# A change to a kernel

A Trainium2 kernel in raw Bass. Each change is traced through the code before it is run; then its result is given, and at the end why.

## The inputs

From the reference program:

~~~python
kernel_name = 'mk_gnn_resnorm_d4_gnn_r64_a272b0'
~~~

The reference program's inputs, by name, type and shape:

~~~text
x: float32 [100000, 48]
src: int32 [50000]
dst: int32 [50000]
edge_attr_48: float32 [50000, 48]
edge_type_8: int32 [50000]
edge_weight: float32 [50000]
edge_weight1: float32 [50000, 1]
L0_gnn_eps: float32 [1]
L2_gnn_weight1: float32 [8, 48, 48]
L2_gnn_weight2: float32 [8, 48, 48]
L2_gnn_bias1: float32 [48]
L2_gnn_bias2: float32 [48]
L3_gnn_theta_w: float32 [48, 48]
L3_gnn_theta_b: float32 [48]
L3_gnn_phi_w: float32 [48, 48]
L3_gnn_phi_b: float32 [48]
~~~

## The kernel

This version passes the check below. Parts that the changes do not touch are left out, as marked.

~~~python
import concourse.bass as bass
from concourse import mybir
from contextlib import ExitStack
F32, I32, F16, BF16 = mybir.dt.float32, mybir.dt.int32, mybir.dt.float16, mybir.dt.bfloat16
ALU, ACT, AX = mybir.AluOpType, mybir.ActivationFunctionType, mybir.AxisListType
N, E, F, R = 100000, 50000, 48, 8
P, T = 128, 4
GE = P * T
U = 4
LU = (4, 4, 2)
NG = -(-E // (GE * U)) * U
NT = NG // U
EP = NG * GE
NC = (NG + 2) * T
RC = R * F // P
# ... lines 16 to 21 stand in the diff
MAIN = HP // 16 * 16
assert HP * LINE == N and ROWS * CHUNKS == LINE and CHUNKS % U == 0
NW = 3 * F + 3
# ... lines 25 to 34 stand in the diff
TW, PW, MW = 4 * F + 1, 2 * F + 1, 2 * F + 3
# ... lines 36 to 40 left out
def wait(eng, sem, value):
    if not isinstance(value, int) or value > 0:
        eng.wait_ge(sem, value)
class Chain:
    def __init__(self, eng, sem, per):
        self.eng, self.sem, self.per = eng, sem, per
    def turn(self, n):
        self.base, self.count = n * self.per, 0
# ... lines 49 to 60 left out
    def sem(self, name):
        self.made.append(self.enter_context(self.nc.semaphore(name)))
        return self.made[-1]
# ... lines 64 to 67 left out
                def _(sp):
                    for s in self.made:
                        sp.sem_clear(s)
# ... lines 71 to 73 left out
def gnn(nc, a, out):
    ctx = ExitStack()
    with ctx:
        def sb(name, shape, dt=F32):
            return ctx.enter_context(nc.sbuf_tensor(name, shape, dt))
        def pair(name, shape, dt=F32):
            return [sb(f"{name}{b}", shape, dt) for b in range(2)]
        def sem(name):
            return ctx.enter_context(nc.semaphore(name))
# ... lines 83 to 89 left out
        lone_rows = edges[0:EP * PW].rearrange("(e w) -> e w", w=PW)
# ... lines 91 to 97 left out
        parent_rows = dram("parent_rows", (EP + 2 * GE, PW))
        first_sum = dram("first_sum", (EP, F))
        deep_sum = [dram(f"deep_sum{k}", (EP + 1, F)) for k in range(2)]
        layer = {k: dram(f"layer{k}", (OFF + EP + 1, F)) for k in (2, 3)}
        lists = dram("lists", (15, LW))
        onehot = dram("onehot", (R + 1, EP))
        onehot_list = dram("onehot_list", (R, EP))
# ... lines 105 to 111 left out
        w1 = sb("w1", [RK, R * F])
# ... lines 113 to 115 left out
        pm = sb("pm", [F, F])
        pmt = sb("pmt", [RK, XL])
# ... lines 118 to 121 left out
        bm = sb("bm", [P, 1])
        lneps = sb("lneps", [P, 1])
        eps100 = sb("eps100", [P, 1])
        zrow = sb("zrow", [1, TW])
        less = sb("less", [1, 1])
        iota1 = sb("iota1", [P, GE])
        far = sb("far", [P, T])
        src = sb("src", [P, NC], I32)
        outf = sb("outf", [P, NC])
        real = sb("real", [P, NC])
        w9 = sb("w9", [P, NC])
# ... lines 133 to 138 stand in the diff
            return table[bass.ds(g * GE + base, GE), :].rearrange("(p t) f -> p (t f)", t=T)
        def cells(table, g, base, c0, c1):
            return table[bass.ds(g * GE + base, GE), c0:c1].rearrange("(p t) f -> p t f", t=T)
# ... lines 142 to 145 left out
        pe_turn, pool_turn, sp_turn = sem("pe_turn"), sem("pool_turn"), sem("sp_turn")
        def slots(name, shape, dt=F32, n=U, scope=ctx):
            return [scope.enter_context(nc.sbuf_tensor(f"{name}{s}", shape, dt)) for s in range(n)]
        ib = slots("ib", [P, 2 * T], I32)
# ... lines 150 to 152 left out
        bank = [ctx.enter_context(nc.psum_tensor(f"bank{b}", [P, GE], F32)) for b in range(8)]
# ... lines 154 to 157 left out
        def loops(u):
            def turns(eng, body, n=NG // u):
                for i in range(2):
                    for s in range(u):
                        body(i, s)
                with eng.Fori(2, n) as i:
                    for s in range(u):
                        body(i, s)
            def turns_of(eng, k):
                return eng.value_load(count[k][0:1, 0:1], min_val=0, max_val=NG // u - 3) + 3
# ... lines 168 to 172 left out
            def part(work, i, s, k, end=None):
                if (end is not None and k <= end) or (end is None and not begun(i, s, k)):
                    return
                work(*back(i, s, k))
            def drained(eng, body, depth, n=NG // u):
                turns(eng, body, n)
                for j in range(depth):
                    body(n + j // u, j % u, j)
            return turns, turns_of, back, begun, part, drained
        turns, turns_of, back, begun, part, drained = loops(U)
        def flat(rows_sb):
            return rows_sb[:, :, :].rearrange("p t f -> p (t f)")
        def to_columns(dst_ps, rows_sb, w=F, c0=0):
            for t in range(T):
                last = nc.tensor.transpose(slot(dst_ps[0:w, :], t), rows_sb[:, t, c0:c0 + w], ident[:, :])
            return last
# ... lines 189 to 224 left out
        def fr(name, shape, dt=F32):
            return front.enter_context(nc.sbuf_tensor(name, shape, dt))
# ... lines 227 to 229 left out
        def fr(name, shape, dt=F32):
            return counting.enter_context(nc.sbuf_tensor(name, shape, dt))
# ... lines 232 to 236 left out
        with ExitStack() as scope:
            def sc(name, shape, dt=F32):
                return scope.enter_context(nc.sbuf_tensor(name, shape, dt))
# ... lines 240 to 248 left out
            s_kind, s_hot, s_w1, s_pm, s_const, s_col, s_chain, s_ei, s_keep, s_rows, s_ends, s_first, s_carry = (
# ... lines 250 to 255 left out
            with nc.Block() as block:
                @block.sync
                def _(sp):
                    for t, n in cols:
                        sp.dma_start(t[:, :], a[n]).then_inc(s_col, 16)
                    sp.dma_start(dr[:, :], a["dst_row"][1:EP + 1].rearrange("(g e) -> g e", e=GE)).then_inc(s_col, 16)
                    sp.dma_start(dn[:, :], a["dst_row"][2:EP + 2].rearrange("(g e) -> g e", e=GE)).then_inc(s_col, 16)
                    sp.dma_start(dp[:, :], a["dst_row"][0:EP].rearrange("(g e) -> g e", e=GE)).then_inc(s_col, 16)
                    sp.dma_start(kind[:, :], a["type_row"].rearrange("(g e) -> g e", e=GE)).then_inc(s_kind, 16)
                    for t, n in consts:
# ... lines 266 to 272 stand in the diff
                    sp.dma_start(pmt[RK - 1:RK, RS:XL], a["below"]).then_inc(s_const, 16)
                    for t, n in wide_consts:
                        sp.dma_start(t[:, :], a[n].partition_broadcast(P)).then_inc(s_const, 16)
# ... lines 276 to 278 left out
                    sp.dma_start(firsts[0][0:1, 0:NG], line_first[0].rearrange("(o g) -> o g", o=1)).then_inc(s_first, 16)
                    sp.wait_ge(s_ends, 2)
                    sp.dma_start(line_first[1].rearrange("(o g) -> o g", o=1), firsts[1][0:1, 1:NG + 1]).then_inc(s_carry, 16)
# ... lines 282 to 286 left out
                    sp.wait_ge(s_hot, 1)
# ... lines 288 to 294 stand in the diff
                    sp.wait_ge(s_first, 32)
                    sp.wait_ge(s_carry, 32)
                @block.gpsimd
                def _(pool):
                    nc.gpsimd.iota(at_i[:, :], pattern=[[1, GE]], base=1, channel_multiplier=GE).then_inc(s_ei, 1)
                    nc.gpsimd.iota(steps_i[:, :], pattern=[[1, LINE]], base=0, channel_multiplier=0).then_inc(s_ei, 1)
                    nc.gpsimd.iota(ei[:, :], pattern=[[GE, NG + 2], [1, T]], base=1, channel_multiplier=T).then_inc(s_ei, 1)
                    nc.gpsimd.iota(one_i[:, :], pattern=[[1, GE]], base=1, channel_multiplier=0).then_inc(s_ei, 1)
                @block.vector
                def _(dve):
# ... lines 305 to 366 left out
                    dve.wait_ge(s_const, 16 * (len(consts) + len(wide_consts) + 6))
# ... lines 368 to 375 left out
                    nc.vector.tensor_tensor(pm[:, :], phi[:, :], theta[:, :], ALU.subtract).then_inc(s_pm, 1)
                    dve.wait_ge(s_carry, 32)
# ... lines 378 to 383 stand in the diff
                nc.gpsimd.indirect_dma_start(
                    out=xdst[:, k * F:(k + 1) * F], out_offset=None, in_=a["x"],
                    in_offset=bass.IndirectOffsetOnAxis(ap=dstc[:, k:k + 1], axis=0)).then_inc(done, 16)
        with Scope(nc) as scope:
            def sc(name, shape, dt=F32):
                return scope.enter_context(nc.sbuf_tensor(name, shape, dt))
            zeros = sc("zeros", [P, ZW])
            flat_lists = lists.rearrange("k l -> (k l)").rearrange("(q l) -> q l", l=LZ)
# ... lines 392 to 401 left out
            s_zeros, s_fill, s_list, s_ends, s_endc, s_mark, s_hots, s_count, s_upto, s_below, s_fin, s_turn = (
                scope.sem(f"h_{n}") for n in ("zeros", "fill", "list", "ends", "endc", "mark", "hots", "count", "upto",
                                              "below", "fin", "turn"))
            with nc.Block() as block:
                @block.sync
                def _(sp):
# ... lines 408 to 411 left out
                    for z in deep_sum:
                        sp.dma_start(z[EP:EP + 1, :], zrow[:, 0:F]).then_inc(s_fill, 16)
                    sp.dma_start(run_rows[0:1, :], zrow[:, :]).then_inc(s_fill, 16)
                    sp.dma_start(upper_rows[0:1, :], zrow[:, 0:PW]).then_inc(s_fill, 16)
                    sp.dma_start(edges[EP * PW:(EP + 1) * PW].rearrange("(o w) -> o w", o=1), zrow[:, 0:PW]).then_inc(s_fill, 16)
                    for z in layer.values():
                        sp.dma_start(z[EP:OFF + 1, :].rearrange("(o e) w -> o (e w)", o=1), zrow[:, 0:2 * F]).then_inc(s_fill, 16)
# ... lines 419 to 428 stand in the diff
                        g = i * 2 + b
                        wait(act, s_hots, g - 1)
                        nc.scalar.copy(marks[b][:, :], col(line_at, g)).then_inc(s_mark, 1)
# ... lines 432 to 434 left out
                    with act.Fori(2, NG // 2) as i:
# ... lines 436 to 438 left out
                    nc.scalar.copy(fixed[:, 0:NG * T * 5].rearrange("p (c w) -> p c w", w=5)[:, :, 0], run_end_c[:, :]).then_inc(s_fixed, 1)
# ... lines 440 to 502 left out
        with Scope(nc) as scope:
            def sc(name, shape, dt=F32):
                return scope.enter_context(nc.sbuf_tensor(name, shape, dt))
            wt = [sc(f"wt{s}", [HP, ROWS, NW]) for s in range(U)]
            nx = [sc(f"nx{s}", [HP, ROWS, F]) for s in range(U)]
            no, nd, nq = ([sc(f"{n}{b}", [HP, ROWS, F]) for b in range(2)] for n in ("no", "nd", "nq"))
# ... lines 509 to 515 stand in the diff
                scope.sem(f"n_{n}") for n in ("c1", "c2", "q1", "q2", "v1", "v2", "v3", "v4", "s1", "s2", "s3", "s4", "x3", "o",
                                              "pc", "xc", "a1", "a3", "a4", "a6", "a7"))
# ... lines 518 to 522 left out
            with nc.Block() as block:
# ... lines 524 to 534 left out
                    def body(i, s, end=None):
                        part(store, i, s, 1, end)
# ... lines 537 to 542 left out
                def _(act):
# ... lines 544 to 560 left out
                    def ends_of(i, s):
                        nc.scalar.copy(wt[s][:, :, NW - 2:NW], node_pos[:, bass.ds((i * U + s) * ROWS, ROWS), :]).then_inc(s_pc, 1)
# ... lines 563 to 571 left out
                        part(lambda *at: square(*at, s_c2, s_q2), i, s, 3, end)
# ... lines 573 to 579 stand in the diff
                def _(dve):
# ... lines 581 to 630 left out
                    def body(i, s, end=None):
                        part(center, i, s, 0, end)
                        part(sum3, i, s, 1, end)
                        part(sum1, i, s, 0, end)
                        part(third, i, s, 1, end)
                        part(second, i, s, 0, end)
                        part(fourth_of, i, s, 1, end)
                        part(second_rows, i, s, 0, end)
                    drained(dve, body, 1, turns_n)
        front.close()
        with Scope(nc) as scope:
            def st(name, w, n=2):
                return slots(name, [P, T, w], n=n, scope=scope)
# ... lines 644 to 651 left out
            wl, em, eu, er, es, place = (
                scope.enter_context(nc.sbuf_tensor(n, [P, T], F32)) for n in ("wl", "em", "eu", "er", "es", "place"))
            psT, psR, psC = bank[0:2], [wide(z, MW) for z in bank[2:4]], bank[4:6]
# ... lines 655 to 686 left out
                    def body(i, s, end=None):
                        part(load, i, s, 0, end)
                        part(store, i, s, 4, end)
                        part(store_list, i, s, 6, end)
# ... lines 691 to 738 left out
                    def body(i, s, end=None):
                        part(relued, i, s, 0, end)
                        part(from_rows, i, s, 1, end)
                        part(run_std, i, s, 1, end)
                        part(unpack, i, s, 3, end)
# ... lines 744 to 781 left out
                    def body(i, s, end=None):
                        part(columns, i, s, 0, end)
                        part(pack_up, i, s, 2, end)
                        part(sums, i, s, 0, end)
# ... lines 786 to 845 left out
        def preparation(k, scope):
            def lt(name):
                return scope.enter_context(nc.sbuf_tensor(f"{name}{k}", [NG, GE], F32))
# ... lines 849 to 853 left out
        def prepare_moves(q, k, made, key_row, out_row):
# ... lines 855 to 862 left out
            if k == 0:
                q.dma_start(lines_of(list_keep[k][1:2, :]), pen[:, :]).then_inc(s_out, 16)
                for r in range(R):
                    q.wait_ge(s_hot, r + 2)
                    q.dma_start(lines_of(onehot_list[r:r + 1, :]), hot[r][:, :]).then_inc(s_out, 16)
            q.wait_ge(s_end, 3)
            q.dma_start(lines_of(lists[out_row:out_row + 1, 1:1 + EP]), after[:, :]).then_inc(s_out, 16)
        def prepare_end(q, k, made):
            q.wait_ge(made[3][2], 16 * (2 if k else 3 + R))
        def prepare_lines(dve, k, made):
            (now, before, after, keep, pen, kind), hot, (total, extra), (s_in, s_total, s_out, s_cnt, s_keep, s_end, s_hot) = made
            dve.wait_ge(s_total, 16)
            nc.vector.tensor_scalar(extra[:, :], total[:, :], float(GE * LU[k] - 1 - 3 * GE * LU[k]), 0.0, ALU.add, ALU.max).then_inc(s_cnt, 1)
# ... lines 876 to 882 stand in the diff
            nc.vector.tensor_scalar(pen[:, :], keep[:, :], 1.0, LOW, ALU.subtract, ALU.mult).then_inc(s_keep, 1)
            nc.vector.tensor_tensor(after[:, :], after[:, :], now[:, :], ALU.is_equal).then_inc(s_end, 1)
            if k == 0:
                nc.vector.tensor_scalar(now[:, :], now[:, :], 1.0, None, ALU.subtract).then_inc(s_hot, 1)
                for r in range(R):
# ... lines 888 to 890 left out
            nc.vector.scalar_tensor_tensor(out=after[:, :], in0=after[:, :], scalar=FAR, in1=now[:, :], op0=ALU.mult, op1=ALU.max).then_inc(s_end, 1)
# ... lines 892 to 896 left out
                    def _(sp):
                        prepare_moves(sp, k, made, key_row, out_row)
                        prepare_end(sp, k, made)
                    @block.vector
                    def _(dve):
                        prepare_lines(dve, k, made)
        with Scope(nc) as scope:
            def st(name, w, n=2):
# ... lines 905 to 911 stand in the diff
            xT = slots("bxT", [RK, GE], scope=scope)
            nb, kp = slots("nb", [F, GE], scope=scope), slots("kp", [XL, GE], scope=scope)
            hm = [slots(f"hm{b}", [P, GE], n=RC, scope=scope) for b in range(2)]
            mw, sc, dT = (slots(n, [w, GE], n=2, scope=scope) for n, w in (("mw", F), ("sc", XL), ("dT", RS)))
            big = {k: sets(("by", "bd", "bq"), [P, T, F], k) for k in (2, 3, 4)}
            few = {k: sets(("bm", "bu", "br", "bs"), [P, T], k) for k in (2, 3, 4)}
            psT, psH, psM, psR, psD = bank[0], bank[2:5], bank[5], wide(bank[6], P), bank[7]
            psTh = wide(bank[7], F)
            s_xa, s_ls, s_oh, s_nb, s_kb, s_kp, s_x2w, s_x3w, s_rtw = (
                [scope.sem(f"b_{n}{s}") for s in range(U)] for n in (
                    "xa", "ls", "oh", "nb", "kb", "kp", "x2w", "x3w", "rtw"))
            s_o = [sem(f"b_o{s}") for s in range(U)]
            parent_no, parent = slots("parent_no", [P, T], scope=scope), st("parent", PW, U)
            s_pg = [sem(f"b_pg{s}") for s in range(U)]
            s_pn, s_pw = ([scope.sem(f"b_{n}{s}") for s in range(U)] for n in ("pn", "pw"))
            s_pi = scope.sem("b_pi")
            (s_ones, s_cols, s_xT, s_h, s_h1, s_m, s_mw, s_scan2, s_scan3, s_rows, s_rc, s_rb, s_d, s_dT, s_th,
# ... lines 929 to 937 stand in the diff
                def _(sp):
                    sp.wait_ge(s_ones, 1)
                    def load(i, s):
                        g = i * U + s
# ... lines 942 to 952 stand in the diff
                        sp.dma_start(kb[s][0:F, :], edge_keep[0:1, bass.ds(g * GE, GE)].to_broadcast([F, GE])).then_inc(s_kb[s], 16)
                        wait(sp, s_scan3, g - U + 1)
                        sp.dma_start(kp[s][RS:XL, :], edge_keep[1:2, bass.ds(g * GE, GE)].to_broadcast([F, GE])).then_inc(s_kp[s], 16)
                    def store_x2(i, s):
                        g = i * U + s
                        sp.wait_ge(s_x2, g + 1)
                        sp.dma_start(rows(layer[2], g, OFF + 1), flat(x2d[s])).then_inc(s_x2w[s], 16)
                    def store_rt(i, s):
# ... lines 961 to 963 left out
                        sp.dma_start(cells(run_rows, g, 1, PW, TW), rt[s][:, :, :]).then_inc(s_rtw[s], 16)
                    def store_x3(i, s):
                        g = i * U + s
# ... lines 967 to 996 stand in the diff
                    def square(k, i, s):
# ... lines 998 to 1004 left out
                    def copy_x(i, s):
# ... lines 1006 to 1012 stand in the diff
                        wait(act, s_th, g - 1)
                        nc.scalar.copy(dT[b][0:F, :], psD[0:F, :]).then_inc(s_dT, 1)
                    def hidden(i, s):
                        g, b = i * U + s, s % 2
                        wait(act, s_m, g - 1)
                        for q in range(RC):
                            act.wait_ge(s_h, RC * g + q + 1)
                            nc.scalar.activation(hm[b][q][:, :], psH[q][:, :], ACT.Relu, bias=bias1[:, q:q + 1]).then_inc(s_h1, 1)
                    def copy_rows(i, s):
# ... lines 1022 to 1024 left out
                        wait(act, s_rtw[s], 16 * i)
                        nc.scalar.copy(rt[s][:, :, F:2 * F], psR[:, :, RS:XL]).then_inc(s_rc, 1)
                    def number(i, s):
# ... lines 1028 to 1036 stand in the diff
                        part(hidden, i, s, 0, end)
# ... lines 1038 to 1040 left out
                        part(lambda *at: root(4, *at), i, s, 3, end)
# ... lines 1042 to 1048 stand in the diff
                    bound = pool.to_reg(N - 1)
                    def scatter(i, s):
# ... lines 1051 to 1057 left out
                    def fetch(i, s):
                        pool.wait_ge(s_pi, i * U + s + 1)
                        wait(pool, s_pw[s], 16 * i)
# ... lines 1061 to 1080 stand in the diff
                        wait(pe, s_mw, g)
                        wait(pe, s_scan3, g)
                        pe.sem_inc(pe_turn, 1)
                        nc.tensor.matmul(psM[0:XL, :], pmt[:, :], xT[s][:, :], start=True, stop=False)
                        for q in range(RC):
                            last = nc.tensor.matmul(psM[0:XL, :], w2[:, q, :], hm[b][q][:, :], start=False, stop=q == RC - 1)
# ... lines 1087 to 1108 left out
                    def sums(i, s):
# ... lines 1110 to 1114 left out
                        to_rows(psR, sc[b], XL).then_inc(s_rows, 1)
                    def body(i, s, end=None):
                        part(columns, i, s, 0, end)
                        part(second, i, s, 1, end)
                        part(cols_d, i, s, 3, end)
                        part(first, i, s, 0, end)
                        part(own, i, s, 3, end)
                        part(sums, i, s, 1, end)
                    pe.wait_ge(s_ones, 1)
                    drained(pe, body, 3)
# ... lines 1125 to 1133 stand in the diff
                    last.then_inc(s_ones, 1)
                    prepare_lines(dve, 0, first_list)
# ... lines 1136 to 1237 left out
                    def _(sp):
                        for z in tables:
                            sp.dma_start(z[0:1, :], zrow[:, 0:z.shape[1]]).then_inc(s_row, 16)
                        sp.wait_ge(s_row, 16 * len(tables))
                    @block.vector
                    def _(dve):
                        for z in clear:
                            nc.vector.memset(z[:, :], 0)
        def level(k, table):
# ... lines 1247 to 1252 left out
            with Scope(nc) as scope:
                def st(name, w, n=2):
                    return slots(f"l{k}_{name}", [P, T, w], n=n, scope=scope)
# ... lines 1256 to 1270 left out
                place, pf, pg = (scope.enter_context(nc.sbuf_tensor(f"l{k}_{n}", [P, T], F32)) for n in ("place", "pf", "pg"))
# ... lines 1272 to 1412 left out
                        def body(i, s, end=None):
                            part(fetch, i, s, 0, end)
                            if k == 1:
                                part(scatter, i, s, late, end)
# ... lines 1417 to 1442 left out
                        def body(i, s, end=None):
                            part(columns, i, s, 0, end)
                            if k < 2:
                                part(pack_up, i, s, packs, end)
                            part(sums, i, s, 0, end)
# ... lines 1448 to 1497 left out
                        def body(i, s, end=None):
                            part(message, i, s, 0, end)
                            part(run_end, i, s, 1, end)
                            part(add_up, i, s, 0, end)
# ... lines 1502 to 1515 left out
                def st(name, n=2):
                    return slots(name, [P, T, F], n=n, scope=scope)
# ... lines 1518 to 1542 left out
                            def body(i, s, end=None):
                                part(load, i, s, 0, end)
                                part(store, i, s, 2, end)
# ... lines 1546 to 1559 left out
                            def number(i, s):
                                nc.scalar.copy(ob[s][:, :], col(oi2, i * U + s)).then_inc(s_obs, 1)
# ... lines 1562 to 1568 left out
                            def body(i, s):
                                stage(i + (s + 2) // U, (s + 2) % U)
                                if mode == "end":
                                    wait(act, s_o[s], i * 16 * T)
                                    number(i, s)
                                if mode != "first":
                                    unload(i, s)
# ... lines 1576 to 1602 left out
                            def body(i, s, end=None):
                                part(fetch, i, s, 0, end)
                                if mode == "end":
                                    part(scatter, i, s, 2, end)
# ... lines 1607 to 1667 left out
                            def body(i, s, end=None):
                                part(message, i, s, 0, end)
                                part(epilogue, i, s, 1, end)
                                part(add_up, i, s, 0, end)
# ... lines 1672 to 1693 left out
        def norm_tiles(scope, tag, b):
            return ([scope.enter_context(nc.sbuf_tensor(f"{tag}{n}{b}", [P, T, F], F32)) for n in ("y", "d", "q")],
                    [scope.enter_context(nc.sbuf_tensor(f"{tag}{n}{b}", [P, T], F32)) for n in ("m", "u", "r", "s")])
        with Scope(nc) as scope:
# ... lines 1698 to 1703 left out
            with nc.Block() as block:
# ... lines 1705 to 1717 left out
                    def body(i, s, end=None):
                        part(load, i, s, 0, end)
                        part(store, i, s, 3, end)
# ... lines 1721 to 1735 left out
                    def body(i, s, end=None):
                        part(root, i, s, 1, end)
                        part(square, i, s, 0, end)
                    drained(act, body, 1, n)
                @block.vector
                def _(dve):
# ... lines 1742 to 1758 left out
                    def scaled(i, s):
# ... lines 1760 to 1763 left out
                        ln.count = 1
                        ln.then(nc.vector.reciprocal(r[:, :], std[:, :]))
                        nc.vector.tensor_tensor(xd(g), d[:, :, :], mid(r[:, :], T), ALU.mult).then_inc(s_xd, 1)
                    def body(i, s, end=None):
                        part(square_sum, i, s, 1, end)
                        part(scaled, i, s, 1, end)
                        part(add, i, s, 0, end)
                    drained(dve, body, 1, n)
# ... lines 1772 to 1778 stand in the diff
            big, few = norm_tiles(scope, "cn", 0)
            psT, psR, psH, psM = bank[0:2], [wide(z, F) for z in bank[2:4]], bank[4:7], bank[7]
            s_kb, s_oh, s_nb, s_sg = ([scope.sem(f"c_{n}{s}") for s in range(U)] for n in ("kb", "oh", "nb", "sg"))
            s_g = [sem(f"c_g{s}") for s in range(U)]
            s_x3 = [scope.sem(f"c_x3{b}") for b in range(2)]
            (s_gap, s_stage, s_cols, s_xT, s_h, s_h1, s_m, s_mw, s_scan, s_rows, s_sum, s_epi, s_xd, s_var, s_std) = (
                scope.sem(f"c_{n}") for n in ("gap", "stage", "cols", "xT", "h", "h1", "m", "mw", "scan", "rows",
                                              "sum", "epi", "xd", "var", "std"))
            with nc.Block() as block:
                @block.sync
                def _(sp):
                    n = turns_of(sp, 0)
                    sp.wait_ge(s_gap, 1)
# ... lines 1792 to 1798 stand in the diff
                        sp.dma_start(kb[s][0:F, :], list_keep[0][0:1, bass.ds(g * GE, GE)].to_broadcast([F, GE])).then_inc(s_kb[s], 16)
                        wait(sp, s_sum, g - U + 1)
                        sp.dma_start(sg[s][:, :, :], cells(held, g, 0, 0, F)).then_inc(s_sg[s], 16)
                    def store(i, s):
                        g = i * U + s
                        sp.wait_ge(s_xd, g + 1)
                        sp.dma_start(rows(layer[3], g, 1), XD[:, bass.ds(g * T * F, T * F)]).then_inc(s_x3[s % 2], 16)
                    def body(i, s, end=None):
                        part(load, i, s, 0, end)
                        part(store, i, s, 3, end)
# ... lines 1809 to 1831 left out
                    def body(i, s, end=None):
                        if end is None:
                            stage(i + (s + 2) // U, (s + 2) % U)
                        part(hidden, i, s, 0, end)
                        part(root, i, s, 2, end)
# ... lines 1837 to 1843 left out
                    def body(i, s):
                        g = i * U + s
                        wait(pool, s_cols, g - U + 1)
                        pool.wait_ge(s_stage, g + 1)
                        pool.sem_inc(pool_turn, 1)
                        for ins in gather(s, layer[2], gb, F):
                            ins.then_inc(s_g[s], 16)
                    turns(pool, body, n)
                @block.tensor
                def _(pe):
# ... lines 1854 to 1868 left out
                    def columns(i, s):
                        g = i * U + s
                        pe.wait_ge(s_g[s], (i + 1) * 16 * T)
                        wait(pe, s_xT, g - 1)
                        pe.sem_inc(pe_turn, 1)
                        to_columns(psT[s % 2], gb[s]).then_inc(s_cols, 1)
                    def first(i, s):
                        g = i * U + s
                        pe.wait_ge(s_xT, g + 1)
                        pe.wait_ge(s_oh[s], (i + 1) * 16)
# ... lines 1879 to 1885 stand in the diff
                        part(sums, i, s, 2, end)
                        part(first, i, s, 0, end)
                    drained(pe, body, 2, n)
                @block.vector
                def _(dve):
                    n = turns_of(dve, 0)
# ... lines 1892 to 1898 stand in the diff
                        y = big[0]
# ... lines 1900 to 1922 left out
                    def body(i, s, end=None):
                        part(weigh, i, s, 1, end)
                        part(add_up, i, s, 1, end)
                        part(epilogue, i, s, 2, end)
                    drained(dve, body, 2, n)
        with Scope(nc) as scope:
            gb, sg = (slots(n, [P, T, F], scope=scope) for n in ("dgb", "dsg"))
            lc = slots("doc", [P, T], scope=scope)
            dT, xT = slots("ddT", [RS, GE], n=2, scope=scope), slots("xT3", [F, GE], n=2, scope=scope)
# ... lines 1932 to 1934 left out
            psT, psR, psM, psD = bank[0:2], [wide(z, F) for z in bank[2:4]], bank[4], bank[5][0:F, :]
# ... lines 1936 to 1977 left out
                    def number(i, s):
                        act.wait_ge(s_lc[s], (i + 1) * 16)
                        wait(act, s_o[s], i * 16 * T)
                        nc.scalar.copy(ob[s][:, :], lc[s][:, :]).then_inc(s_obs, 1)
                    def body(i, s, end=None):
                        if end is None:
                            stage(i + (s + 2) // U, (s + 2) % U)
                        part(own, i, s, 0, end)
                        part(copies, i, s, 0, end)
                        part(number, i, s, 2, end)
                        part(root, i, s, 2, end)
# ... lines 1989 to 1996 left out
                    def fetch(i, s):
                        g = i * U + s
                        wait(pool, s_cols, g - U + 1)
                        pool.wait_ge(s_stage, g + 1)
                        pool.sem_inc(pool_turn, 1)
                        for ins in gather(s, layer[3], gb, F):
                            ins.then_inc(s_g[s], 16)
# ... lines 2004 to 2012 left out
                    def body(i, s, end=None):
                        part(fetch, i, s, 0, end)
                        part(scatter, i, s, 3, end)
# ... lines 2016 to 2047 left out
                    def body(i, s, end=None):
                        part(columns, i, s, 0, end)
                        part(total, i, s, 1, end)
                        part(message, i, s, 0, end)
# ... lines 2052 to 2081 left out
                    def body(i, s, end=None):
                        part(epilogue, i, s, 2, end)
                        part(add_up, i, s, 0, end)
# ... lines 2085 to 2128 left out
~~~

## The check

Each version is built for the chip and then run in the instruction-level simulator with its race detector on. The run must end, and the outputs must be finite and agree with the reference within bounds. A version can fail by a data race, a semaphore race, a deadlock, NaN or inf, wrong values, a read of memory that it has not written, or a refusal by the build. The simulator fills memory that was never written with NaN and refuses most reads of bytes that still belong to an earlier tile.

## Change 1, to the kernel above

~~~diff
--- before.py
+++ after.py
@@ -16,6 +16,7 @@
 XW = F + 1
 HP = 125
 LINE = N // HP
+EARLY = 32
 HALF = LINE // 2
 ROWS = 20
 CHUNKS = LINE // ROWS
@@ -25,10 +26,10 @@
 K3 = 3
 RS = 64
 XL = RS + F
-RK = XL + R + 1
+XB = 2 * F
+RK = XB + R + 1
 ZW = 1920
-FILL = EP * F // P // NT
-assert FILL * NT * P == EP * F
+assert EP * F % (P * ZW) == 0
 LW = 52352
 LZ = 15 * LW // P
 OFF = EP + 1
@@ -133,6 +134,7 @@
         fixed3 = sb("fixed3", [P, K3, NG * T * 5], BF16)
         iota_h = sb("iota_h", [P, GE], F16)
         count = [sb(f"count{k}", [1, 1], I32) for k in range(3)]
+        count_b = sb("count_b", [1, 1], I32)
         def col(ap, g):
             return ap[:, bass.ds(g * T, T)]
         def rows(table, g, base=0):
@@ -266,7 +268,7 @@
                         sp.dma_start(t[:], a[n]).then_inc(s_const, 16)
                     sp.wait_ge(s_w1, 1)
                     sp.dma_start(w1[0:F, :], a["w1"]).then_inc(s_const, 16)
-                    sp.dma_start(w1[XL:RK, :], a["apart"]).then_inc(s_const, 16)
+                    sp.dma_start(w1[XB:RK, :], a["apart"]).then_inc(s_const, 16)
                     sp.dma_start(w2[:, :, 0:F], a["w2"]).then_inc(s_const, 16)
                     sp.dma_start(thi[F:F + 1, :], a["theta_b"].partition_broadcast(1)).then_inc(s_const, 16)
                     sp.dma_start(thi[F + 1:F + 2, :], a["phi_b"].partition_broadcast(1)).then_inc(s_const, 16)
@@ -288,7 +290,7 @@
                     for r in range(R):
                         sp.dma_start(onehot[r:r + 1, :].rearrange("o (g e) -> (o g) e", e=GE), hot[r][:, :]).then_inc(s_rows, 16)
                     sp.wait_ge(s_pm, 1)
-                    sp.dma_start(pmt[RS:XL, RS:XL], pm[:, :]).then_inc(s_pm, 16)
+                    sp.dma_start(pmt[F:XB, RS:XL], pm[:, :]).then_inc(s_pm, 16)
                     sp.wait_ge(s_rows, 16 * (2 + R))
                     sp.wait_ge(s_const, 16 * (len(consts) + len(wide_consts) + 6))
                     sp.wait_ge(s_pm, 17)
@@ -378,6 +380,7 @@
                     dc.then(nc.vector.tensor_scalar(ends[0][:, 0:GE], ends[1][:, 0:GE], carry[:, 0:1], None, ALU.min))
                     dve.wait_ge(s_pm, 1)
                     dc.last()
+        s_late, s_clear = sem("n_late"), sem("n_clear")
         def fetch_dst(g, done):
             for t in range(T):
                 k = g * T + t
@@ -419,10 +422,19 @@
                     for j in range(3):
                         sp.dma_start(flat_lists[:, j * ZW:(j + 1) * ZW], zeros[:, :]).then_inc(s_list, 16)
                     sp.dma_start(flat_lists[:, 3 * ZW:LZ], zeros[:, 0:LZ - 3 * ZW]).then_inc(s_list, 16)
+                    for z in (*deep_sum, *layer.values()):
+                        zr = z[0:EP, :].rearrange("(p r) f -> p (r f)", p=P)
+                        for j in range(EP * F // P // ZW):
+                            sp.dma_start(zr[:, j * ZW:(j + 1) * ZW], zeros[:, :]).then_inc(s_clear, 16)
                     sp.wait_ge(s_list, 64)
                     for r in (3, 8, 12):
                         sp.dma_start(lists[r:r + 1, 0:1], less[:, :]).then_inc(s_fill, 16)
                     sp.wait_ge(s_fill, 16 * (2 + 3 + 2 + 3))
+                    sp.wait_ge(s_clear, 16 * (4 * EP * F // P // ZW))
+                @block.gpsimd
+                def _(pool):
+                    for g in range(EARLY):
+                        fetch_dst(g, s_late)
                 @block.scalar
                 def _(act):
                     def mark(i, b):
@@ -509,7 +521,6 @@
             nm, ns1, ns2, ns3, ns4, nr1, nr2, nr3, nr4, nu1, nu2, nv2, nu3, nu4, nv4 = (
                 sc(n, [HP, ROWS]) for n in ("nm", "ns1", "ns2", "ns3", "ns4", "nr1", "nr2", "nr3", "nr4", "nu1", "nu2", "nv2",
                                             "nu3", "nu4", "nv4"))
-            s_late = sem("n_late")
             s_nx, s_tw = ([scope.sem(f"n_{n}{s}") for s in range(U)] for n in ("nx", "tw"))
             s_ow = [scope.sem(f"n_ow{b}") for b in range(2)]
             (s_c1, s_c2, s_q1, s_q2, s_v1, s_v2, s_v3, s_v4, s_s1, s_s2, s_s3, s_s4, s_x3, s_o, s_pc, s_xc, s_a1, s_a3, s_a4, s_a6, s_a7) = (
@@ -573,7 +584,7 @@
                     drained(act, body, 4, turns_n)
                 @block.gpsimd
                 def _(pool):
-                    for g in range(NG):
+                    for g in range(EARLY, NG):
                         fetch_dst(g, s_late)
                     pool.wait_ge(s_late, NG * 16 * T)
                 @block.vector
@@ -876,7 +887,10 @@
             dve.wait_ge(s_cnt, 1)
             nc.vector.tensor_copy(count[k][:, :], extra[:, :]).then_inc(s_cnt, 1)
             dve.wait_ge(s_cnt, 2)
-            nc.vector.tensor_scalar(count[k][:, :], count[k][:, :], (GE * LU[k]).bit_length() - 1, None, ALU.logical_shift_right)
+            nc.vector.tensor_scalar(count[k][:, :], count[k][:, :], (GE * LU[k]).bit_length() - 1, None, ALU.logical_shift_right).then_inc(s_cnt, 1)
+            if k == 0:
+                dve.wait_ge(s_cnt, 3)
+                nc.vector.tensor_scalar(count_b[:, :], count[k][:, :], NT - 4, None, ALU.min).then_inc(s_cnt, 1)
             dve.wait_ge(s_in, 16 * (4 if k == 0 else 3))
             nc.vector.tensor_tensor(keep[:, :], now[:, :], before[:, :], ALU.is_equal).then_inc(s_end, 1)
             dve.wait_ge(s_end, 1)
@@ -905,7 +919,7 @@
                 return slots(name, [P, T, w], n=n, scope=scope)
             def sets(names, shape, k):
                 return [scope.enter_context(nc.sbuf_tensor(f"{n}{k}_", shape, F32)) for n in names]
-            xa, ls, rt = st("xa", PW, U), st("lsb", XL, U), st("rt", 2 * F, U)
+            xa, ls, rt = st("xa", PW, U), st("lsb", PW, U), st("rt", 2 * F, U)
             x2d, x3d, xo = st("x2d", F, U), st("x3d", F, U), st("xob", F, U)
             ob = slots("ob", [P, T], I32, scope=scope)
             own_row = slots("own_row", [P, T], scope=scope)
@@ -929,9 +943,25 @@
              s_x2, s_x3, s_xo, s_y4, s_own) = (scope.sem(f"b_{n}") for n in (
                  "ones", "cols", "xT", "h", "h1", "m", "mw", "scan2", "scan3", "rows", "rc", "rb", "d", "dT", "th",
                  "x2", "x3", "xo", "y4", "own"))
-            zeros = scope.enter_context(nc.sbuf_tensor("bzeros", [P, FILL], F32))
-            s_fill = scope.sem("b_fill")
             first_list = preparation(0, scope)
+            s_count = first_list[3][3]
+            def listed(eng, body, after, depth):
+                for i in range(2):
+                    for s in range(U):
+                        body(i, s, listed=True)
+                eng.wait_ge(s_count, 4)
+                m = eng.value_load(count_b[0:1, 0:1], min_val=0, max_val=NT - 4) + 3
+                with eng.Fori(2, m) as i:
+                    for s in range(U):
+                        body(i, s, listed=True)
+                after(m)
+                with eng.Fori(m, NT) as i:
+                    for s in range(U):
+                        body(i, s)
+                for j in range(depth):
+                    body(NT + j // U, j % U, j)
+            def part_of(i):
+                return i - 1 if not isinstance(i, int) or i > 0 else NT - 1
             s_cen, s_sq, s_var, s_std, s_ln = ({k: scope.sem(f"b_{n}{k}") for k in (2, 3, 4)} for n in ("cen", "sq", "var", "std", "ln"))
             with nc.Block() as block:
                 @block.sync
@@ -942,11 +972,10 @@
                         wait(sp, s_own, g - U + 1)
                         sp.dma_start(xa[s][:, :, :], cells(upper_rows, g, 1, 0, PW)).then_inc(s_xa[s], 16)
                         wait(sp, s_cols, g - U + 1)
-                        sp.dma_start(ls[s][:, :, 0:F], cells(lone_rows, g, 0, 0, F)).then_inc(s_ls[s], 16)
-                        sp.dma_start(ls[s][:, :, RS:XL], cells(lone_rows, g, 0, F, 2 * F)).then_inc(s_ls[s], 16)
+                        sp.dma_start(ls[s][:, :, :], cells(lone_rows, g, 0, 0, PW)).then_inc(s_ls[s], 16)
                         wait(sp, s_m, g - U + 1)
                         sp.sem_inc(sp_turn, 1)
-                        sp.dma_start(xT[s][XL:RK, :], onehot[:, bass.ds(g * GE, GE)]).then_inc(s_oh[s], 16)
+                        sp.dma_start(xT[s][XB:RK, :], onehot[:, bass.ds(g * GE, GE)]).then_inc(s_oh[s], 16)
                         wait(sp, s_mw, g - U + 1)
                         sp.dma_start(nb[s][:, :], a["norm_row"][bass.ds(g * GE, GE)].partition_broadcast(F)).then_inc(s_nb[s], 16)
                         wait(sp, s_scan2, g - U + 1)
@@ -967,30 +996,37 @@
                         sp.wait_ge(s_x3, g + 1)
                         sp.dma_start(rows(layer[3], g, OFF + 1), flat(x3d[s])).then_inc(s_x3w[s], 16)
                     def load_numbers(i, s):
-                        g = i * U + s
-                        wait(sp, s_pi, g - U + 1)
+                        wait(sp, s_pi, i * U + s - U + 1)
                         sp.sem_inc(sp_turn, 1)
-                        sp.dma_start(parent_no[s][:, :], lists[0:1, bass.ds(g * GE + 1, GE)].rearrange("o (p t) -> (o p) t", t=T)).then_inc(s_pn[s], 16)
+                        sp.dma_start(parent_no[s][:, :], lists[0:1, bass.ds((part_of(i) * U + s) * GE + 1, GE)].rearrange("o (p t) -> (o p) t", t=T)).then_inc(s_pn[s], 16)
                     def store_parents(i, s):
-                        g = i * U + s
                         sp.wait_ge(s_pg[s], (i + 1) * 16 * T)
                         sp.sem_inc(sp_turn, 1)
-                        sp.dma_start(rows(parent_rows, g), flat(parent[s])).then_inc(s_pw[s], 16)
-                    def clear(i, s):
-                        z = (*deep_sum, *layer.values())[s]
-                        sp.dma_start(z[0:EP, :].rearrange("(p r) f -> p (r f)", p=P)[:, bass.ds(i * FILL, FILL)], zeros[:, :]).then_inc(s_fill, 16)
-                    def body(i, s, end=None):
+                        sp.dma_start(rows(parent_rows, part_of(i) * U + s), flat(parent[s])).then_inc(s_pw[s], 16)
+                    def rest_of_parents(m):
+                        for s in range(U):
+                            store_parents(m, s)
+                            sp.wait_ge(s_pw[s], (m + 1) * 16)
+                        sp.sem_inc(sp_turn, 1)
+                        past = turns_of(sp, 0)
+                        for s in range(2):
+                            sp.dma_start(rows(parent_rows, past * U + s), flat(parent[s])).then_inc(s_pw[s], 16)
+                            sp.wait_ge(s_pw[s], (m + 2) * 16)
+                        sp.sem_inc(sp_turn, 1)
+                    def body(i, s, end=None, listed=False):
                         part(load, i, s, 0, end)
-                        part(load_numbers, i, s, 0, end)
-                        part(clear, i, s, 0, end)
-                        part(store_x2, i, s, 2, end)
-                        part(store_rt, i, s, 3, end)
-                        part(store_x3, i, s, 4, end)
-                        part(store_parents, i, s, 5, end)
-                    drained(sp, body, 5)
-                    sp.wait_ge(s_fill, 16 * NG)
+                        if listed:
+                            load_numbers(i + 1, s)
+                        part(store_x2, i, s, 3, end)
+                        part(store_rt, i, s, 4, end)
+                        part(store_x3, i, s, 5, end)
+                        if listed:
+                            store_parents(i, s)
                     for s in range(U):
-                        for done in (s_x2w, s_rtw, s_x3w, s_pw):
+                        load_numbers(0, s)
+                    listed(sp, body, rest_of_parents, 5)
+                    for s in range(U):
+                        for done in (s_x2w, s_rtw, s_x3w):
                             sp.wait_ge(done[s], 16 * NT)
                 @block.scalar
                 def _(act):
@@ -1006,7 +1042,7 @@
                         g = i * U + s
                         act.wait_ge(s_cols, g + 1)
                         wait(act, s_m, g - U + 1)
-                        nc.scalar.copy(xT[s][0:XL, :], psT[0:XL, :]).then_inc(s_xT, 1)
+                        nc.scalar.copy(xT[s][0:XB, :], psT[0:XB, :]).then_inc(s_xT, 1)
                     def copy_d(i, s):
                         g, b = i * U + s, s % 2
                         act.wait_ge(s_d, g + 1)
@@ -1028,9 +1064,10 @@
                         act.wait_ge(s_pn[s], (i + 1) * 16)
                         wait(act, s_pg[s], i * 16 * T)
                         nc.scalar.copy(ib[s][:, 0:T], parent_no[s][:, :]).then_inc(s_pi, 1)
-                    def body(i, s, end=None):
+                    def body(i, s, end=None, listed=False):
                         part(copy_x, i, s, 0, end)
-                        part(number, i, s, 1, end)
+                        if listed:
+                            number(i + 1, s)
                         part(lambda *at: square(2, *at), i, s, 0, end)
                         part(copy_d, i, s, 3, end)
                         part(lambda *at: root(2, *at), i, s, 0, end)
@@ -1042,7 +1079,9 @@
                         part(copy_rows, i, s, 1, end)
                     prepare_moves(act, 0, first_list, 3, 6)
                     act.wait_ge(s_ones, 1)
-                    drained(act, body, 3)
+                    for s in range(U):
+                        number(0, s)
+                    listed(act, body, lambda m: None, 3)
                     prepare_end(act, 0, first_list)
                 @block.gpsimd
                 def _(pool):
@@ -1061,20 +1100,23 @@
                         pool.sem_inc(pool_turn, 1)
                         for ins in gather(s, upper_rows, parent, PW):
                             ins.then_inc(s_pg[s], 16)
-                    def body(i, s):
-                        fetch(i, s)
-                        scatter(i, s)
-                    turns(pool, body)
+                    def body(i, s, end=None, listed=False):
+                        if listed:
+                            fetch(i + 1, s)
+                        part(scatter, i, s, 3, end)
+                    for s in range(U):
+                        fetch(0, s)
+                    listed(pool, body, lambda m: None, 3)
                     for s in range(U):
                         pool.wait_ge(s_o[s], NT * 16 * T)
                 @block.tensor
                 def _(pe):
                     def columns(i, s):
                         g = i * U + s
-                        pe.wait_ge(s_ls[s], (i + 1) * 32)
+                        pe.wait_ge(s_ls[s], (i + 1) * 16)
                         wait(pe, s_xT, g)
                         pe.sem_inc(pe_turn, 1)
-                        to_columns(psT, ls[s], XL).then_inc(s_cols, 1)
+                        to_columns(psT, ls[s], XB).then_inc(s_cols, 1)
                     def second(i, s):
                         g, b = i * U + s, s % 2
                         pe.wait_ge(s_h1, RC * (g + 1))
@@ -1125,9 +1167,6 @@
                 @block.vector
                 def _(dve):
                     ln = {k: Chain(dve, s_ln[k], n) for k, n in ((2, 3), (3, 3), (4, 2))}
-                    nc.vector.memset(zeros[:, :], 0.0)
-                    for z in ls:
-                        nc.vector.memset(z[:, :, F:RS], 0.0)
                     for b in range(2):
                         nc.vector.memset(sc[b][32:RS, :], 1.0)
                         last = nc.vector.memset(dT[b][32:RS, :], 1.0)
@@ -1772,7 +1811,7 @@
         with Scope(nc) as scope:
             gb = slots("cgb", [P, T, F], scope=scope)
             sg = slots("csg", [P, T, F], scope=scope)
-            xT = slots("xT", [XL + R, GE], scope=scope)
+            xT = slots("xT", [XB + R, GE], scope=scope)
             hm = [slots(f"chm{b}", [P, GE], n=RC, scope=scope) for b in range(2)]
             mw = slots("cmw", [F, GE], n=2, scope=scope)
             nb = slots("cnb", [F, GE], scope=scope)
@@ -1792,7 +1831,7 @@
                     def load(i, s):
                         g = i * U + s
                         wait(sp, s_h, RC * (g - U + 1))
-                        sp.dma_start(xT[s][XL:XL + R, :], onehot_list[:, bass.ds(g * GE, GE)]).then_inc(s_oh[s], 16)
+                        sp.dma_start(xT[s][XB:XB + R, :], onehot_list[:, bass.ds(g * GE, GE)]).then_inc(s_oh[s], 16)
                         wait(sp, s_mw, g - U + 1)
                         sp.dma_start(nb[s][:, :], lists[4:5, bass.ds(g * GE + 1, GE)].to_broadcast([F, GE])).then_inc(s_nb[s], 16)
                         wait(sp, s_scan, g - U + 1)
@@ -1879,7 +1918,7 @@
                         pe.sem_inc(pe_turn, 1)
                         for q in range(RC):
                             wait(pe, s_h1, RC * (g - 1) + q + 1)
-                            nc.tensor.matmul(psH[q][:, :], w1[0:XL + R, q * P:(q + 1) * P], xT[s][:, :], start=True, stop=True).then_inc(s_h, 1)
+                            nc.tensor.matmul(psH[q][:, :], w1[0:XB + R, q * P:(q + 1) * P], xT[s][:, :], start=True, stop=True).then_inc(s_h, 1)
                     def body(i, s, end=None):
                         part(columns, i, s, 0, end)
                         part(second, i, s, 1, end)
@@ -1892,7 +1931,7 @@
                     epi = Chain(dve, s_epi, 5)
                     for x in xT:
                         nc.vector.memset(x[32:RS, :], 0.0)
-                        last = nc.vector.memset(x[RS:XL, :], 0.0)
+                        last = nc.vector.memset(x[RS:XB, :], 0.0)
                     last.then_inc(s_gap, 1)
                     def epilogue(i, s):
                         g = i * U + s
~~~

### Trace

1. Hunks in order.
   - Constants: `EARLY = 32`, `XB = 2 * F`, `RK = XB + R + 1`; `FILL` goes.
   - `count_b`, [1, 1] I32, is new.
   - `w1[XB:RK]` and `pmt[F:XB, RS:XL]` replace the old rows.
   - `s_late` is now created ahead of the list scope; `s_clear` is new.
   - The list scope gains zero DMAs into four tables and a gpsimd block of 32 `fetch_dst` calls; the node scope then fetches 32..99.
   - `prepare_lines` gains an increment and a `min`.
   - Scope b: `ls` becomes PW wide with one load; `listed`, `part_of` and `rest_of_parents` appear; store depths become 3, 4, 5; scatter gets depth 3; `zeros`, its memset and the F:RS memsets of `ls` go.
   - Scope c: `xT` becomes [XB + R, GE], with matching load, matmul and memset.

2. Numbers. NG = 100, NT = 25, EP = 51200, F = 48, PW = 97, RS = 64, XL = 112, XB = 96 and RK = 105. Before the change RK was 121.

3. Are the clears counted and placed correctly? EP*F/P = 19200, and 19200/1920 = 10 pieces per table. Four tables give 40 DMAs, or 640. The wait is 16 * (9830400 // 128 // 1920) = 16 * 40 = 640. The `s_fill` DMAs write `z[EP:EP + 1]` and `z[EP:OFF + 1]`, while the clears write `z[0:EP]`, so they are disjoint. The same sync queue has already used `zeros` for the list DMAs above; the memset's wait stands in left-out lines before them. The block holds until 640, so `zeros` is not freed under a DMA.

4. Do the early fetches survive the scope's end? `s_late` is created with `sem`, not `scope.sem`, so the scope's `sem_clear` does not touch it. It reaches 32*64 = 2048 from the first part and 6400 after both, and `pool.wait_ge(s_late, NG * 16 * T)` needs exactly 6400. Destinations `xdst[:, k * F:(k + 1) * F]` are distinct for each k. The allocation of `xdst` and the write of `dstc` are in left-out lines. Nothing printed puts either after this scope, and no more can be closed here.

5. Row layout in scope b. `ls` is [P, T, 97], and `cells(lone_rows, g, 0, 0, PW)` has the same shape. `to_columns(psT, ls[s], XB)` reads columns 0..95 and puts them on partitions 0..95 of bank 0. The copy is `xT[s][0:XB, :]`, start 0. The DMA writes rows 96..104, nine rows, matching `onehot` (R+1, EP). The stationary operand `pmt[:, :]` is [105, 112], giving output `psM[0:XL]` of 112 rows, within 128. Rows 48..95 now hold the second half and meet `pmt[F:XB, RS:XL]`, and row 104 meets `below`. The arithmetic is the same with the gap removed.

6. Is `ls` column 96 written in DRAM? It was not loaded before. `lone_rows` is a PW-wide view of `edges`, and its writer is left out. The column enters no printed matmul, so any harm would be limited to a read of unwritten DRAM. Printed lines do not show that.

7. Wait on `ls`: one DMA of 16 per trip, and `pe.wait_ge(s_ls[s], (i + 1) * 16)`. First trip 16, last trip 400. It matches. The removed F:RS memset covered columns that no longer exist as a gap.

8. `w1` gap rows 48..95 must be zero against the new second half. `sp.wait_ge(s_w1, 1)` precedes the loads, and the fill behind it is left out. In scope c, `w1[0:104]` meets `xT` of 104 rows. Memsets start at 32 and 64 with 32 partitions each, so 48..95 are zero before `s_gap`, and the DMA writes 96..103. The shapes agree and the starts are quadrant starts.

9. `count_b`. `s_cnt` climbs 1, 2, 3 (shift), 4 (min). The `min` is behind `dve.wait_ge(s_cnt, 3)`, so the same-engine read is fenced as the Trainium skill's Vector engine page requires. `first_list[3][3]` is `s_cnt` by the unpacking order. `listed` waits for 4 before `value_load`, so `count[0]` is also ready for `turns_of(sp, 0)`. With c true turns, m = min(c, 24) and m is at least 3.

10. Do the parts cover the list? Index 0 maps to part 24 and index i to part i-1. Indices 0..m cover parts 24 and 0..m-1. For c = 25, m = 24 covers parts 0..23 and 24, so all of them. For c = 10, parts 0..9 and 24 are covered. The past-end rows `past * U + s`, s = 0, 1, reach at most tile 101, and the table has EP + 2*GE rows, i.e. tiles 0..101. If past = 24 they rewrite tiles 96 and 97, after `sp.wait_ge(s_pw[s], (m + 1) * 16)` has completed every earlier store of those slots. That write-after-write is ordered.

11. Parent pipeline by hand. Prologue: load_numbers(0, s), number(0, s), fetch(0, s).
    - Body 0, s = 0: `load_numbers(1, 0)` waits `s_pi` >= 1, met by number(0, 0). `number(1, 0)` waits `s_pn[0]` >= 32 and `s_pg[0]` >= 64, met by fetch(0, 0). `fetch(1, 0)` waits `s_pi` >= 5 and `s_pw[0]` >= 16, met by `store_parents(0, 0)` in sync body 0. That store waits only for `s_pg[0]` >= 64. No cycle.
    - Middle trip, i = 5, s = 2: the load waits 23, which is number(5, 2). It closes likewise.
    - Last: body m-1 fetches index m, and `rest_of_parents` waits `s_pg[s]` >= (m+1)*64 and `s_pw[s]` = (m+1)*16, then (m+2)*16 for two slots. `parent` is not overwritten, since no fetch m+1 exists.

12. Can the new depths deadlock? Write g for the tile. Sync body g issues store_x2(g-3), store_rt(g-4) and store_x3(g-5). The slot reuse of `x3d` for g needs store_x3(g-4), issued in sync body g+1. That body's load waits counts g-2, meaning tile g-3 of `s_own`, `s_cols`, `s_m`, `s_mw` and the scans, none of which needs x3 of g. `rt` for g needs store_rt(g-4), in body g. Scatter(g-4) is in pool body g-1 behind fetch(g+3), which needs number(g+3) of scalar body g-1 and store_parents(g-1) of sync body g-1. The slot reuses point to earlier bodies, and neither number(g+3) nor store_parents(g-1) waits for fetch(g+3). The vector order is partly unseen, but nothing printed reverses it.

13. Drain. Sync with depth 5: j = 0, 1, 2 store x2 tiles 97, 98, 99; j = 0..3 store rt 96..99; j = 0..4 store x3 95..99. Each semaphore reaches 16*25. Pool drains scatter for j = 0..2, tiles 97..99, and `s_o` then meets NT*64. `Fori(m, NT)` has at least one trip since m <= 24. `s_pw` is dropped from the final wait because it is met inside `rest_of_parents`.

14. Tile data past the list is a copy of real rows instead of a zero row. It is finite, and lists past the end select nothing in the printed code. Later readers of `parent_rows` are left out; their reach is not shown to exceed two tiles past the end.

15. Weighing. No printed line yields a fault. The riskiest new access is the pair of past-end stores, closed by `sp.wait_ge(s_pw[s], (m + 1) * 16)` and the table's `EP + 2 * GE` rows. What remains is unseen, among it where `xdst` lives, the writer of column 96, and later readers of `parent_rows`. The expectation is that this version passes.

Verdict before the run: it passes the check (chance of passing: 75 in 100).

### Result

The version passed the check. It also gave the right result on a Trainium2 chip.

## Why change 1 passed

A near version produced NaN or inf:

~~~text
NonfiniteError: parent_rows has 49664 nan elements, 100%
~~~

From that version to this one:

~~~diff
--- before.py
+++ after.py
@@ -1008,4 +1008,10 @@
                             store_parents(m, s)
                             sp.wait_ge(s_pw[s], (m + 1) * 16)
+                        sp.sem_inc(sp_turn, 1)
+                        past = turns_of(sp, 0)
+                        for s in range(2):
+                            sp.dma_start(rows(parent_rows, past * U + s), flat(parent[s])).then_inc(s_pw[s], 16)
+                            sp.wait_ge(s_pw[s], (m + 2) * 16)
+                        sp.sem_inc(sp_turn, 1)
                     def body(i, s, end=None, listed=False):
                         part(load, i, s, 0, end)
~~~

After the change only list parts 0 to m-1 and part 24 reach `parent_rows`; before it, all 25 parts did. The easiest break is a reader that looks past the list's last turn. The printed stages look two tiles ahead: `stage(i + (s + 2) // U, (s + 2) % U)`. In the last turn, s = 2 and s = 3 name tiles `past * U` and `past * U + 1`. Unless past is 24, no part covers them.

The lines that keep it right are `for s in range(2):` with `sp.dma_start(rows(parent_rows, past * U + s), flat(parent[s]))`. They put finite rows there, inside a table of `EP + 2 * GE` rows, or 102 tiles. Each slot's earlier stores are complete by `sp.wait_ge(s_pw[s], (m + 1) * 16)`.

The near version lacks these stores. Its message counts 49664 NaN elements, 100%; 512 * 97 = 49664, exactly one tile of `GE` rows by `PW`. So one whole tile was read with nothing written in it, likely tile `past * U`. The instruction that reads it is not printed and the message does not name it. The rule is the check's own: memory never written holds NaN. On a chip the near version was not run.

The trace in hindsight. Step 10 decided it, by counting the parts and placing the two extra tiles inside the table. Its reasoning, and step 15's, justify that the past-end stores are in bounds and ordered, but not why they are needed: the look-ahead of two tiles was not derived, and step 14 left the readers of `parent_rows` open. The near run supplies that reason. The pass settles the doubts on column 96 of `ls` (step 6), on `xdst` and `dstc` (step 4), on the `w1` gap (step 8) and on the partly unseen vector order (step 12), all of which rested on left-out lines.

To carry over. When a change stops filling a DRAM table at a runtime count, compare the last tile written with the furthest tile that any prefetching reader names, and check that the tiles between are written and lie inside the table.
